# A change to a kernel

A Trainium2 kernel in raw Bass. Each change is traced through the code before it is run; then its result is given, and at the end why.

## The inputs

From the reference program:

~~~python
kernel_name = 'mk_flamingo_gated_d4_seqx_r8_4c2d30'
~~~

The reference program's inputs, by name, type and shape:

~~~text
x: float32 [16, 56, 256]
ctx_512: float32 [16, 1500, 64]
g_xattn: float32 [4]
g_ffn: float32 [4]
L0_xattn_Wq: float32 [256, 256]
L0_xattn_Wkv_expand: float32 [512, 64]
L0_xattn_Wout: float32 [256, 256]
L0_ffn_router_weight: float32 [64, 256]
L0_ffn_router_bias: float32 [64]
L0_ffn_expert_bias: float32 [64, 256]
L1_xattn_Wq: float32 [2048, 256]
L1_xattn_w_kc_q: float32 [16, 128, 192]
L1_xattn_w_kc_kv: float32 [16, 128, 64]
L1_xattn_W_qr: float32 [16, 192, 64]
L1_xattn_W_kr: float32 [16, 64, 64]
L1_xattn_Wo: float32 [256, 2048]
L1_ffn_w_gate: float32 [1024, 256]
L1_ffn_w_up: float32 [1024, 256]
L1_ffn_w_down: float32 [256, 1024]
L2_xattn_Wq: float32 [2048, 256]
L2_xattn_w_kc_q: float32 [16, 128, 192]
L2_xattn_w_kc_kv: float32 [16, 128, 64]
L2_xattn_W_qr: float32 [16, 192, 64]
L2_xattn_W_kr: float32 [16, 64, 64]
L2_xattn_Wo: float32 [256, 2048]
L2_ffn_SU_ug: float32 [256]
L2_ffn_SU_dp: float32 [1024]
L2_ffn_Wscale_ug: float32 [2048]
L2_ffn_Wscale_dp: float32 [256]
L2_ffn_W_up: float32 [1024, 256]
L2_ffn_W_gate: float32 [1024, 256]
L2_ffn_W_down: float32 [256, 1024]
L3_xattn_Wq: float32 [256, 256]
L3_xattn_Wkv_expand: float32 [512, 64]
L3_xattn_Wout: float32 [256, 256]
L3_ffn_router_w: float32 [8, 256]
L3_ffn_w_gate_up: float32 [8, 256, 1024]
L3_ffn_w_down: float32 [8, 512, 256]
L3_ffn_shared_gate_up: float32 [256, 1024]
L3_ffn_shared_down: float32 [512, 256]
~~~

## The kernel

This version passes the check below. Parts that the changes do not touch are left out, as marked.

~~~python
from contextlib import ExitStack
import numpy as np
import concourse.bass as bass
from concourse import mybir
F32 = mybir.dt.float32
F32R = mybir.dt.float32r
BF16 = mybir.dt.bfloat16
ACT = mybir.ActivationFunctionType
ALU = mybir.AluOpType
X = mybir.AxisListType.X
B, S, C = 16, 56, 256
T = B * S
TP = 2 * S
NT = T // TP
HALF = T // 2
CC = C // 128
LK, DC = 1500, 64
NH = 16
HP = NH // 2
HD = C // NH
SK = 64
# ... lines 22 to 33 left out
def constants():
# ... lines 35 to 43 left out
    c = {"ident": np.eye(128, dtype=np.float32), "had256": hadamard(256), "had128": hadamard(128)}
# ... lines 45 to 53 left out
    q, k = np.arange(128)[:, None] % 64, np.arange(SK)[None, :]
# ... lines 55 to 64 left out
        self.eng, self.sem, self.n = eng, sem, 0
# ... lines 66 to 79 left out
        at = 0
# ... lines 81 to 88 left out
        return buffer[tuple(slice(0, n) for n in shape)], (at, words)
    def free(self, where):
        self.taken.remove(where)
class Alloc:
    def __init__(self, nc, ctx, stage, arena):
        self.nc, self.ctx, self.stage, self.arena = nc, ctx, stage, arena
    def sb(self, name, shape, dt=F32):
        if self.arena is None:
            return self.ctx.enter_context(self.nc.sbuf_tensor(f"{self.stage}_{name}", shape, dt))
        buffer, where = self.arena.place(f"{self.stage}_{name}", shape, dt)
        self.ctx.callback(self.arena.free, where)
        return buffer
    def ps(self, name, shape, dt=F32):
        return self.ctx.enter_context(self.nc.psum_tensor(f"{self.stage}_{name}", shape, dt))
    def sem(self, name):
        s = self.nc.alloc_semaphore(f"{self.stage}_{name}")
        USED.append(s)
        return s
class Weights:
# ... lines 108 to 115 stand in the diff
        self.loads += [(buffer if part is None else part(buffer), src) for part, src in loads]
        return buffer
# ... lines 118 to 123 stand in the diff
        for dst, src in self.loads:
            sp.dma_start(dst, src).then_inc(self.came, 16)
    def wait(self, engine):
        engine.wait_ge(self.came, 16 * len(self.loads))
class Nothing:
    clear = load = wait = staticmethod(lambda engine: None)
USED = []
def clear_semaphores(nc):
    nc.clear_and_free_semaphores(list(USED))
    USED.clear()
    nc.all_engine_barrier()
class Norm:
    def __init__(self, nc, a, g, turned=None, moments=False):
        self.nc, self.g, self.moments = nc, g, moments
        self.stats_done = a.sem("ln_stats_done")
        self.mv_ready = a.sem("ln_mv_ready")
        self.std = a.sb("ln_std", [TP, NT])
        self.rstd = a.sb("ln_rstd", [TP, NT])
        self.shift = a.sb("ln_shift", [TP, NT])
        self.turned = turned or a.ps("ln_turned", [128, 2, 512])
# ... lines 144 to 172 left out
    def scalar_tile(self, act, t):
        act.wait_ge(self.turned_ready, t + 1)
        act.copy(self.g.xnT[:, :, t * TP:(t + 1) * TP],
                 self.turned[:, t % 2, 0:2 * TP].rearrange("p (c n) -> p c n", c=CC)).then_inc(self.xnT_ready, 1)
# ... lines 177 to 179 left out
    def tensor_tile(self, pe, t):
# ... lines 181 to 184 left out
        for c in range(CC):
            last = pe.transpose(self.turned[:, t % 2, c * TP:(c + 1) * TP],
                                g.xn[:, t, c * 128:(c + 1) * 128], g.ident[0:TP, 0:TP])
# ... lines 188 to 192 left out
        g, at = self.g, slice(t, t + 1)
# ... lines 194 to 204 left out
    dve.wait_ge(stats_done, t + 1)
    return dve.bn_aggr(g.mv[:, t, :], g.stats[:, t, :])
def begin(nc, g, d, ahead):
    with ExitStack() as ctx:
        a = Alloc(nc, ctx, "begin", g.arena)
        came = a.sem("came")
        stats_done = a.sem("stats_done")
        done = a.sem("done")
        raw = a.sb("gates_raw", [128, 8])
        with nc.Block() as block:
            @block.sync
            def _(sp):
                sp.dma_start(g.x[:, :, :], d["x"].rearrange("(t p) c -> p t c", p=TP)).then_inc(came, 16)
                sp.dma_start(g.ident[:, :], d["ident"]).then_inc(came, 16)
                sp.dma_start(raw[:, 0:4], d["g_xattn"].partition_broadcast(128)).then_inc(came, 16)
                sp.dma_start(raw[:, 4:8], d["g_ffn"].partition_broadcast(128)).then_inc(came, 16)
                ahead.load(sp)
                ahead.wait(sp)
# ... lines 223 to 228 stand in the diff
            def _(act):
                act.wait_ge(came, 64)
# ... lines 231 to 238 stand in the diff
    w.headmask = w.put([128, 8], (None, d["headmask"]))
    return w
def causal_attention(nc, g, d, layer, weights, ahead, magnitudes=None, loads=None, loaded=True):
    gate = g.gates[0:TP, layer:layer + 1]
    NP = B // 2
    with ExitStack() as ctx:
        a = Alloc(nc, ctx, f"xattn{layer}", g.arena)
        wq, wkv, wo, ctxT, causal, headmask = weights.wq, weights.wkv, weights.wo, weights.ctxT, weights.causal, weights.headmask
        kT = a.sb("kT", [128, CC, B, SK])
        values = a.sb("values", [128, B, HP, 2, HD])
        qT = a.sb("qT", [128, CC, T + 8])
        if layer:
            keys, sc = a.sb("keys", [128, 8, 8, SK]), a.sb("scores", [128, 3, NH, SK])
        else:
            place = g.q[:, :, :].rearrange("p j t -> p (j t)")
            keys = place[:, 0:64 * SK].rearrange("p (n h k) -> p n h k", n=8, h=8)
            sc = place[:, 64 * SK:64 * SK + 3 * NH * SK].rearrange("p (n h k) -> p n h k", n=3, h=NH)
        mx = a.sb("mx", [128, 2, NH])
        den = a.sb("den", [128, 2, NH])
        wT = a.sb("weightsT", [128, 2, HP, 128])
        oT = a.sb("outT", [128, CC, T]) if layer else g.fold[:, :, :].rearrange("p j n -> p (j n)")[:, 0:CC * T].rearrange("p (c n) -> p c n", c=CC)
# ... lines 260 to 264 left out
        maskb = a.sb("maskb", [128, 8, SK], BF16)
        identb = a.sb("identb", [128, 128], BF16)
        ps_a = a.ps("ps_a", [128, 2, 512])
        ps_s = (ps_a, norm.turned)
        ps_t = a.ps("ps_t", [128, 2, 512])
        ps_o = a.ps("ps_o", [128, 512])
        ps_y = a.ps("ps_y", [128, 512])
# ... lines 272 to 280 left out
        turned = a.sem("turned")
        wT_ready = a.sem("wT_ready")
        o_done = a.sem("o_done")
        o_taken = a.sem("o_taken")
        y_done = a.sem("y_done")
# ... lines 286 to 288 left out
        def take_context(engine, copy, v):
            for n in range(v, KV + VV, 2):
                engine.wait_ge(prod, n + 1)
                if n < KV:
                    c, h = n // 2, n % 2
                    copy(kT[:, c, 8 * h:8 * h + 8, :],
                         ps_a[:, n % 2, :].rearrange("p (b k) -> p b k", k=SK)).then_inc(ctx_taken[v], 1)
                    continue
                if n - v == KV:
                    engine.wait_ge(zeroed, 1)
                b = n - KV
                to = ps_a[:, n % 2, 0:C].rearrange("p (j e k) -> p j e k", j=HP, e=2)
                copy(values[0:64, b, :, 0, :], to[0:64, :, 0, :])
                copy(values[64:128, b, :, 1, :], to[64:128, :, 1, :]).then_inc(ctx_taken[v], 1)
        with nc.Block() as block:
            @block.sync
            def _(sp):
                if not loaded:
                    weights.load(sp)
                if magnitudes is not None:
                    sp.dma_start(lanes[:, :], d["L1_lanes"]).then_inc(lanes_came, 16)
                ahead.load(sp)
                if loads is not None:
                    loads(sp)
                ahead.wait(sp)
            @block.gpsimd
            def _(pool):
                pool.memset(values[:, :, :, :, :], 0.0).then_inc(zeroed, 1)
                pool.memset(qT[:, :, T:T + 8], 0.0).then_inc(zeroed, 1)
                pool.tensor_copy(identb[:, :], g.ident[:, :]).then_inc(zeroed, 1)
                weights.wait(pool)
                pool.tensor_copy(maskb[:, :, :], causal[:, :].unsqueeze(1).to_broadcast([128, 8, SK])).then_inc(zeroed, 1)
                ahead.clear(pool)
                for v in range(2):
                    pool.wait_ge(ctx_taken[v], KV // 2)
                for n in range(2 * B):
                    b, c = n // 2, n % 2
                    if n >= 8:
                        pool.wait_ge(scores_done, (n - 8) // 4 + 1)
                    pool.tensor_tensor(keys[:, n % 8, :, :],
                                       kT[:, c, b, :].unsqueeze(1).to_broadcast([128, 8, SK]),
                                       headmask[:, :].unsqueeze(2).to_broadcast([128, 8, SK]),
                                       ALU.mult).then_inc(keys_ready, 1)
# ... lines 332 to 337 stand in the diff
                        if n >= 2:
                            pe.wait_ge(ctx_taken[n % 2], n // 2)
                        pe.matmul(ps_a[:, n % 2, :], wkv[:, c * 128:(c + 1) * 128],
                                  ctxT[:, 8 * h:8 * h + 8, 0, :], start=True, stop=True).then_inc(prod, 1)
                        n += 1
                for b in range(B):
                    pe.wait_ge(ctx_taken[n % 2], n // 2)
                    pe.matmul(ps_a[:, n % 2, 0:C], ctxT[:, b, :, :], wkv[:, C:2 * C],
                              start=True, stop=True).then_inc(prod, 1)
                    n += 1
                norm.tensor(pe)
                pe.wait_ge(norm.xnT_ready, NT)
                for m in range(CC):
                    for h in range(2):
                        if m:
                            pe.wait_ge(taken, n - KV - VV - 1)
                        else:
                            pe.wait_ge(ctx_taken[n % 2], (KV + VV) // 2)
                        for c in range(CC):
# ... lines 357 to 374 left out
                def output(p):
                    pe.wait_ge(weights_ready, p + 1)
                    for j in range(HP):
                        if j % 4 == 0 and p >= 1:
                            pe.wait_ge(wT_ready, 2 * p)
                        last = pe.transpose(ps_t[:, j // 4, (j % 4) * 128:(j % 4) * 128 + 128],
                                            sc[:, p % 3, 2 * j:2 * j + 2, :], g.ident[:, :])
                        if j % 4 == 3:
                            last.then_inc(turned, 1)
                    pe.wait_ge(wT_ready, 2 * p + 2)
                    if p >= 1:
                        pe.wait_ge(o_taken, p)
                    for e in range(2):
                        for j in range(HP):
                            c, r = j // 4, 32 * (j % 4)
                            last = pe.matmul(ps_o[r:r + 32, c * 128 + e * 64:c * 128 + e * 64 + 64],
                                             values[:, 2 * p + e, j, :, :], wT[:, p % 2, j, e * 64:e * 64 + 64],
                                             start=True, stop=True, tile_position=(0, r))
                    last.then_inc(o_done, 1)
                def project(p):
# ... lines 395 to 397 left out
                    for c in range(CC):
                        last = pe.matmul(ps_y[0:TP, 0:C], oT[:, c, p * TP:(p + 1) * TP], wo[:, c, :],
                                         start=(c == 0), stop=(c == CC - 1))
                    last.then_inc(y_done, 1)
# ... lines 402 to 409 left out
            def _(act):
                take_context(act, act.copy, 0)
# ... lines 412 to 416 left out
                        act.mul(qT[:, m, h * HALF:(h + 1) * HALF], ps_a[:, n % 2, 0:HALF], HD ** -0.5).then_inc(taken, 1)
                        n += 1
                def exp(p):
                    act.wait_ge(shifted, p + 1)
                    act.activation(sc[:, p % 3, :, :], sc[:, p % 3, :, :], ACT.Exp).then_inc(exp_done, 1)
                def take(p):
                    for h in range(2):
                        act.wait_ge(turned, 2 * p + h + 1)
                        if p >= 2 and h == 0:
                            act.wait_ge(o_done, p - 1)
                        act.copy(wT[:, p % 2, 4 * h:4 * h + 4, :],
                                 ps_t[:, h, :].rearrange("p (j n) -> p j n", j=4)).then_inc(wT_ready, 1)
                    act.wait_ge(o_done, p + 1)
                    act.copy(oT[:, :, p * TP:(p + 1) * TP].rearrange("q c (e s) -> q c e s", e=2),
                             ps_o[:, 0:256].rearrange("q (c e s) -> q c e s", c=2, e=2)[:, :, :, 0:S]).then_inc(o_taken, 1)
                for p in range(NP + 2):
                    if p >= 2:
                        take(p - 2)
                    if p < NP:
# ... lines 436 to 441 stand in the diff
                if magnitudes is not None:
                    dve.wait_ge(lanes_came, 16)
                    dve.tensor_reduce(magnitudes, lanes[:, :], X, ALU.add, apply_absolute_value=True).then_inc(lanes_summed, 1)
                def soft(p):
                    u = p % 2
                    dve.wait_ge(scores_done, p + 1)
                    if p >= 3:
                        dve.wait_ge(turned, 2 * p - 4)
                    if p >= 2:
                        dve.wait_ge(weights_ready, p - 1)
                    scores = ps_s[p % 2][:, :, :].rearrange("p c (h k) -> p (c h) k", k=SK)
                    step(dve.tensor_reduce(mx[:, u, :], scores, X, ALU.max))
                    dve.tensor_tensor(sc[:, p % 3, :, :], scores, mx[:, u, :].unsqueeze(2).to_broadcast([128, NH, SK]),
                                      ALU.subtract).then_inc(shifted, 1)
                def normalise(p):
                    u = p % 2
                    dve.wait_ge(exp_done, p + 1)
                    step(dve.tensor_reduce(den[:, u, :], sc[:, p % 3, :, :], X, ALU.add))
                    step(dve.reciprocal(mx[:, u, :], den[:, u, :]))
                    dve.tensor_tensor(sc[:, p % 3, :, :], sc[:, p % 3, :, :],
                                      mx[:, u, :].unsqueeze(2).to_broadcast([128, NH, SK]),
                                      ALU.mult).then_inc(weights_ready, 1)
                def add(p):
                    dve.wait_ge(y_done, p + 1)
                    dve.scalar_tensor_tensor(out=g.x[:, p, :], in0=ps_y[0:TP, 0:C], scalar=gate, in1=g.x[:, p, :],
                                             op0=ALU.mult, op1=ALU.add).then_inc(x_done, 1)
                for p in range(NP + 4):
                    if p >= 4:
                        add(p - 4)
                    if p < NP:
                        soft(p)
                    if 1 <= p <= NP:
                        normalise(p - 1)
def top8_weights(nc, g, d):
# ... lines 476 to 482 stand in the diff
    gate = g.gates[0:TP, 4:5]
    with ExitStack() as ctx:
        a = Alloc(nc, ctx, "ffn0", g.arena)
        rw, bias, eb = weights.rw, weights.bias, weights.eb
        e = a.sb("e", [TP, NT, E])
        rest = a.sb("rest", [TP, NT, E])
        m8 = a.sb("m8", [TP, NT, 8])
# ... lines 490 to 496 stand in the diff
        ps_t = a.ps("ps_t", [128, 2, 512])
        ps_y = a.ps("ps_y", [128, 2, 512])
        logits = a.sem("logits")
        shifted = a.sem("shifted")
        exp_done = a.sem("exp_done")
# ... lines 502 to 507 stand in the diff
        chain = a.sem("dve_chain")
        with nc.Block() as block:
            @block.sync
            def _(sp):
                ahead.load(sp)
                ahead.wait(sp)
# ... lines 514 to 519 stand in the diff
                for t in range(NT):
                    pe.wait_ge(norm.xnT_ready, t + 1)
                    for c in range(CC):
                        last = pe.matmul(ps_l[0:TP, t * E:(t + 1) * E], g.xnT[:, c, t * TP:(t + 1) * TP], rw[:, c, :],
                                         start=(c == 0), stop=(c == CC - 1))
# ... lines 525 to 545 stand in the diff
                step = Chain(dve, chain)
                wide = lambda v: v.unsqueeze(2).to_broadcast([TP, NT, E])
                dve.wait_ge(logits, 1)
                step(dve.tensor_tensor(e[:, :, :], ps_l[0:TP, :].rearrange("p (t e) -> p t e", e=E),
                                       bias[:, :].unsqueeze(1).to_broadcast([TP, NT, E]), ALU.add))
                step(dve.tensor_reduce(mx[:, :], e[:, :, :], X, ALU.max))
                dve.tensor_tensor(e[:, :, :], e[:, :, :], wide(mx[:, :]), ALU.subtract).then_inc(shifted, 1)
                dve.wait_ge(exp_done, 1)
                step(dve.tensor_reduce(den[:, :], e[:, :, :], X, ALU.add))
                step(dve.reciprocal(mx[:, :], den[:, :]))
                for t in range(NT):
                    step(dve.max(m8[:, t, :], e[:, t, :]))
                    step(dve.match_replace(rest[:, t, :], m8[:, t, :], e[:, t, :], 0.0))
                step(dve.tensor_tensor(e[:, :, :], e[:, :, :], rest[:, :, :], ALU.subtract))
                dve.tensor_tensor(e[:, :, :], e[:, :, :], wide(mx[:, :]), ALU.mult).then_inc(w_ready, 1)
                step(dve.tensor_reduce(top[:, :], m8[:, :, :], X, ALU.add))
                step(dve.tensor_tensor(top[:, :], top[:, :], mx[:, :], ALU.mult))
                for t in range(NT):
                    dve.wait_ge(y_done, t + 1)
                    ins = dve.scalar_tensor_tensor(out=y[:, t, :], in0=g.xn[:, t, :], scalar=top[:, t:t + 1],
                                                   in1=ps_y[0:TP, t % 2, 0:C], op0=ALU.mult, op1=ALU.add)
# ... lines 567 to 573 left out
def latent_outputs(a, norm):
    return dict(ps=norm.turned, folded=a.sem("folded"), taken=a.sem("folded_taken"))
def out_weights_tensor(pe, f, wkv, wo):
    for j in range(HP):
        if j >= 2:
            pe.wait_ge(f["taken"], j - 1)
        for e in range(2):
            last = pe.matmul(f["ps"][64 * e:64 * e + 64, j % 2, 0:C], wkv[:, 2 * j + e, :], wo[:, 2 * j + e, :],
                             start=True, stop=True)
        last.then_inc(f["folded"], 1)
def out_weights_scalar(act, f, fold):
    for j in range(HP):
        act.wait_ge(f["folded"], j + 1)
        act.copy(fold[:, j, :], f["ps"][:, j % 2, 0:C]).then_inc(f["taken"], 1)
class LatentFirst:
    THIRD = LK // 3
    MAX_ROWS = 32
    def __init__(self, nc, g, d, layer):
        self.d = d
        self.ctx = ExitStack()
        self.a = a = Alloc(nc, self.ctx, f"latent{layer}", g.arena)
# ... lines 595 to 610 left out
    def part(self, m):
# ... lines 612 to 622 left out
        for to, v, at, n in ((0, 0, 0, DC), (0, 1, DC // 2, DC // 2), (DC // 2, 1, 0, DC // 2)):
# ... lines 624 to 626 left out
        u, at = b % 3, b % 2 * DC
# ... lines 628 to 650 left out
    def rope_product(self, pool, p, m):
        at, x = self.part(m), self.rawT[p % 2]
# ... lines 653 to 656 left out
    def rope_sum(self, pool, p, m):
        at, x = self.part(m), self.rawT[p % 2]
# ... lines 659 to 686 left out
    def high_keys(self, act, p):
# ... lines 688 to 691 left out
        act.copy(self.high[:, :], self.rawT[p % 2][:, 0, :]).then_inc(self.high_ready, 1)
def plain_weights(nc, g, d):
    w = Weights(nc, g, "q1_w")
    both = lambda name, n: [d[name].rearrange("r (j e i) -> r j e i", j=HP, e=2)[:, :, e, :] for e in range(2)]
    w.wqrT = w.put([128, HP, DQ], *((lambda v, e=e: v[64 * e:64 * e + 64, :, :], both("L1_wqrT", DQ)[e]) for e in range(2)))
    w.wkrT = w.put([128, HP, 2, DC], *((lambda v, e=e: v[64 * e:64 * e + 64, :, e, :], both("L1_wkrT", DC)[e]) for e in range(2)))
    w.zeros = [w.wkrT]
    w.wcqT = w.put([DQ // 2, 2, NH, HK], (None, d["L1_wcqT"].rearrange("i (u h k) -> i u h k", u=2, h=NH)))
    w.wq = w.put([128, NH, C], (None, d["L1_wq"].rearrange("k (h n) -> k h n", h=NH)))
    w.wkv = w.put([128, NH, DC], (None, d["L1_wkv"].rearrange("k (h n) -> k h n", h=NH)))
    w.wo = w.put([128, NH, C], (None, d["L1_wo"].rearrange("k (h n) -> k h n", h=NH)))
    return w
def queries_plain(nc, g, d, q, fold, w, first):
    IC = DQ // 2
    with ExitStack() as ctx:
        a = Alloc(nc, ctx, "q1", g.arena)
        wqrT, wkrT, wcqT, wq, wkv, wo = w.wqrT, w.wkrT, w.wcqT, w.wq, w.wkv, w.wo
# ... lines 709 to 715 left out
        ps_y = a.ps("ps_y", [128, 2, 512])
        ps_q = a.ps("ps_q", [128, 2, 512])
        z_done, z_ready, y_done, y_ready, a_done, a_ready, q_done, q_taken = (
            a.sem(n) for n in ("z_done", "z_ready", "y_done", "y_ready", "a_done", "a_ready", "q_done", "q_taken"))
        with nc.Block() as block:
# ... lines 721 to 731 left out
            def _(pe):
# ... lines 733 to 739 left out
                def fold_y(j):
# ... lines 741 to 743 left out
                    for e in range(2):
                        for u in range(2):
                            last = pe.matmul(ps_y[:, j % 2, e * 128:(e + 1) * 128], wcqT[:, u, 2 * j + e, :], z[:, j % 2, u, :, :],
                                             start=(u == 0), stop=(u == 1))
                    last.then_inc(y_done, 1)
# ... lines 749 to 767 left out
                out_weights_tensor(pe, f, wkv, wo)
# ... lines 769 to 780 left out
            def _(act):
                def take_z(j):
                    act.wait_ge(z_done, j + 1)
                    if j >= 2:
                        act.wait_ge(y_done, j - 1)
                    act.copy(z[:, j % 2, :, :, :].rearrange("p u e n -> p (u e n)"), ps_z[0:IC, j % 2, 0:256]).then_inc(z_ready, 1)
                def take_y(j):
                    act.wait_ge(y_done, j + 1)
                    if j >= 2:
                        act.wait_ge(a_done, j - 1)
                    act.copy(y[:, j % 2, :, :, :].rearrange("p u e n -> p (u e n)"), ps_y[:, j % 2, 0:256]).then_inc(y_ready, 1)
                def take_a(j):
                    act.wait_ge(a_done, j + 1)
                    src = ps_q[:, j % 2, :].rearrange("p (c e v n) -> p c e v n", c=CC, e=2, v=2)
                    for e in range(2):
                        last = act.copy(aw[:, j, :, e, :], src[:, :, e, e, :])
# ... lines 797 to 806 left out
                for n in range(2 * HP):
                    j, h = n // 2, n % 2
                    act.wait_ge(q_done, n + 1)
                    act.copy(q[:, j, h * HALF:(h + 1) * HALF], ps_q[:, n % 2, 0:HALF]).then_inc(q_taken, 1)
# ... lines 811 to 815 left out
def roped_weights(nc, g, d):
# ... lines 817 to 819 left out
    w.wqrT = w.put([128, 2, HP, 2, DQ // 2], *((lambda b, e=e, v=v: b[64 * e:64 * e + 64, v, :, e, :], wqr[:, v, :, e, :])
                                               for e in range(2) for v in range(2)))
    w.wkrT = w.put([128, HP, 2, DC], *((lambda b, e=e: b[64 * e:64 * e + 64, :, e, :], wkr[:, :, e, :]) for e in range(2)))
    w.zeros = [w.wqrT, w.wkrT]
    w.wcq = w.put([128, NH, DQ], (None, d["L2_wcq"].rearrange("k (h i) -> k h i", h=NH)))
    w.wq = w.put([128, NH, C], (None, d["L2_wq"].rearrange("k (h n) -> k h n", h=NH)))
    return w
def queries_roped(nc, g, d, q, fold, w, first):
# ... lines 828 to 831 left out
    with ExitStack() as ctx:
# ... lines 833 to 839 left out
        with ExitStack() as folding:
            b = Alloc(nc, folding, "q2_out", g.arena)
            wkv = b.sb("wkv", [128, NH, DC])
# ... lines 843 to 847 left out
        norm = Norm(nc, a, g, turned=ps_q[:, 1, :, :], moments=True)
# ... lines 849 to 852 left out
        with nc.Block() as block:
            @block.sync
            def _(sp):
                sp.dma_start(wkv[:, :, :], d["L2_wkv"].rearrange("k (h n) -> k h n", h=NH)).then_inc(came_o, 16)
# ... lines 857 to 864 left out
            def _(pe):
# ... lines 866 to 888 left out
                out_weights_tensor(pe, f, wkv, wo)
# ... lines 890 to 920 left out
            def _(act):
                for n in range(3 * QUADS):
                    act.wait_ge(z_done, n + 1)
                    act.copy(z[:, n, :, :, :].rearrange("p v e n -> p (v e n)"), ps_q[:, 0, n % 2, 0:256]).then_inc(z_ready, 1)
                for h in range(NH):
                    act.wait_ge(g_done, h + 1)
                    act.copy(G[:, :, :, h * LO:(h + 1) * LO],
# ... lines 928 to 930 left out
                for group in range(2 * QUADS):
# ... lines 932 to 934 left out
                    for bank in range(2):
                        act.wait_ge(q_done, 3 * group + 2 + bank)
                        act.copy(q[:, 2 * k + bank, h * HALF:(h + 1) * HALF], ps_q[:, group % 2, bank, 0:HALF]).then_inc(q_taken, 1)
            @block.vector
            def _(dve):
                norm.vector(dve)
                dve.wait_ge(came_o, 48)
                for n in range(NU):
# ... lines 943 to 945 left out
                    for i, (source, table) in enumerate(((0, 0), (1, 1), (1, 2), (0, 3))):
                        dve.tensor_tensor(ur[:, n % BUF, i, :].rearrange("p (b s) -> p b s", s=S),
                                          ps_g[:, n % 2, source, 0:HALF].rearrange("p (b s) -> p b s", s=S),
                                          rope[:, table, n % 3, :].unsqueeze(1).to_broadcast([128, B // 2, S]),
# ... lines 950 to 971 left out
def latent_attention(nc, g, d, layer, q, n):
# ... lines 973 to 976 left out
    NPAIR = B // 2
# ... lines 978 to 982 left out
    with ExitStack() as ctx:
        a = Alloc(nc, ctx, f"latent{layer}", g.arena)
# ... lines 985 to 995 left out
        w = [nc.alloc_sbuf_tensor_at(f"latent{layer}_w{u}", [KP, G8], F32, offset=g.xnT_at + 4 * G8 * u) for u in range(2)]
        w += [a.sb(f"w{u}", [KP, G8]) for u in range(2, 4)]
        mask = nc.alloc_sbuf_tensor_at(f"latent{layer}_mask", [MAX_ROWS, QTL, 128], F32, offset=g.xn_at)
# ... lines 999 to 1008 left out
        names = ("mask_came", "cleared", "qh_ready", "ql_ready", "max_scores", "max_ready", "max_turned", "row_ready",
                 "scores_done", "exp_done", "av_done", "rec_ready", "o_ready", "out_turned", "out_taken")
        (mask_came, cleared, qh_ready, ql_ready, max_scores, max_ready, max_turned, row_ready,
# ... lines 1012 to 1014 left out
        with nc.Block() as block:
            @block.sync
            def _(sp):
# ... lines 1018 to 1037 left out
                for b in range(B - 1):
                    if b + 2 < B:
                        store_queries(b + 2)
                    store_low_queries(b + 1)
                    if b + 2 < B:
# ... lines 1043 to 1049 left out
            def _(pool):
# ... lines 1051 to 1056 left out
                pool.memset(mx[:, :, :], 0.0).then_inc(cleared, 1)
                pool.memset(val[1][:, :, DC:DC + 1], 1.0).then_inc(cleared, 1)
                pool.wait_ge(cleared, 2)
                for u in range(2):
                    pool.memset(qB[u][64:128, :].bitcast(F32), 0.0).then_inc(cleared, 1)
                pool.memset(kB[2][64:128, :].bitcast(F32), 0.0).then_inc(cleared, 1)
                pool.wait_ge(cleared, 5)
                pool.memset(kB[2][64:64 + MAX_ROWS, :].bitcast(F32), 1.0).then_inc(cleared, 1)
                pool.wait_ge(cleared, 6)
# ... lines 1066 to 1068 left out
                for b in range(B - 1):
                    if b + 2 < B:
# ... lines 1071 to 1082 left out
            def _(pe):
                def score_for_max(b, j, alone=False):
# ... lines 1085 to 1089 left out
                    for m in range(3):
                        last = pe.matmul((spare if alone and j % 2 else psW)[:, m, 0:THIRD], qA[u][:, j * 128:(j + 1) * 128], kA[u][:, n.part(m)],
                                         start=True, stop=True)
                    last.then_inc(max_scores, 1)
                def turn_maxima(b):
                    pe.wait_ge(max_ready, b * QTL + QTL)
                    pe.transpose(psW[0:MAX_ROWS, 0, 0:128], mx[:, b % 2, :], g.ident[:, :]).then_inc(max_turned, 1)
# ... lines 1097 to 1120 left out
                def turn_output(b):
                    pe.wait_ge(o_ready, b + 1)
                    for e in range(2):
                        for at, c, r, many in HALVES[e]:
                            last = pe.transpose(psW[0:DC, e, at:at + many], osb[r:r + many, c, :], g.ident[r:r + many, r:r + many])
                    last.then_inc(out_turned, 1)
                pe.wait_ge(cleared, 6)
# ... lines 1128 to 1130 left out
                for b in range(B):
                    ahead = b + 1 < B
                    for i in range(KT // 2):
# ... lines 1134 to 1139 left out
                        if ahead and i <= 4:
# ... lines 1141 to 1143 left out
                        if ahead and i == 5:
# ... lines 1145 to 1147 left out
                        if ahead and i <= 3:
# ... lines 1149 to 1151 left out
                turn_output(B - 1)
            @block.scalar
            def _(act):
                def high_queries(b):
# ... lines 1156 to 1158 left out
                    act.copy(qh[b % 2][:, :].rearrange("p (j s) -> p j s", s=S), q[:, :, b * S:(b + 1) * S]).then_inc(qh_ready, 1)
                def take_output(b):
                    act.wait_ge(out_turned, b + 1)
                    act.copy(q[0:64, :, b * S:(b + 1) * S], psW[0:DC, 0, 0:GH].rearrange("p (j s) -> p j s", s=S)).then_inc(out_taken, 1)
# ... lines 1163 to 1168 left out
                for b in range(B):
                    for t in range(KT):
# ... lines 1171 to 1173 left out
                        if t == 2 and b + 2 < B:
                            high_queries(b + 2)
                        if t == (3 if b else 9) and b % 2 == 0 and b + 2 < B:
                            n.high_keys(act, b // 2 + 1)
                take_output(B - 1)
            @block.vector
            def _(dve):
# ... lines 1181 to 1183 left out
                def take_maxima(b):
                    dve.wait_ge(max_turned, b + 1)
                    dve.wait_ge(cleared, 6)
# ... lines 1187 to 1199 left out
                dve.wait_ge(cleared, 6)
# ... lines 1201 to 1203 left out
                for b in range(B):
# ... lines 1205 to 1207 left out
                    for j in range(QTL):
                        if b + 1 < B:
                            maximum(b + 1, j)
                    if b + 1 < B:
                        take_maxima(b + 1)
                normalise(B - 1)
                take_output(B - 1)
def latent_output(nc, g, layer, q, fold, ahead):
    gate = g.gates[0:TP, layer:layer + 1]
    with ExitStack() as ctx:
        a = Alloc(nc, ctx, f"out{layer}", g.arena)
        ps = a.ps("ps", [128, 2, 512])
        y_done, x_done, stats_done = a.sem("y_done"), a.sem("x_done"), a.sem("stats_done")
        norm = Norm(nc, a, g)
        with nc.Block() as block:
            @block.sync
            def _(sp):
                ahead.load(sp)
                ahead.wait(sp)
            @block.tensor
            def _(pe):
                for t in range(NT):
# ... lines 1230 to 1234 left out
                    last.then_inc(y_done, 1)
# ... lines 1236 to 1248 left out
            def _(dve):
                for t in range(NT):
                    dve.wait_ge(y_done, t + 1)
# ... lines 1252 to 1257 left out
def latent_layer(nc, g, d, layer, queries, weights, following):
    first = LatentFirst(nc, g, d, layer)
    queries(nc, g, d, g.q, g.fold, weights, first)
    weights.ctx.close()
    latent_attention(nc, g, d, layer, g.q, first)
    ahead = following(nc, g, d)
    latent_output(nc, g, layer, g.q, g.fold, ahead)
    return ahead
# ... lines 1266 to 1275 left out
def ternary_weights(nc, g, d):
    w = Weights(nc, g, "ffn1_w")
    split = lambda m, n: lambda v: v[:, m, :].rearrange("p (c n) -> p c n", c=n)
    w.wf = w.put([128, 3, 2 * FF], *((split(m, n), d[name].rearrange("(c p) n -> p c n", p=128))
                                     for m, (name, n) in enumerate((("L1_gate", CC), ("L1_up", CC), ("L1_down", FF // 128)))))
    w.had256 = w.put([128, CC, C], (None, d["had256"].rearrange("(c p) n -> p c n", p=128)))
    w.had128 = w.put([128, 128], (None, d["had128"]))
    w.part = w.put([48, 3], (None, d["lanes"]))
    return w
def ternary_ffn(nc, g, w, ahead):
    gate = g.gates[0:TP, 5:6]
    NF = FF // 128
    with ExitStack() as ctx:
        a = Alloc(nc, ctx, "ffn1", g.arena)
        wf, had256, had128, part = w.wf, w.had256, w.had128, w.part
# ... lines 1291 to 1312 left out
        ps_t = a.ps("ps_t", [128, 2, 512])
        ps_y = a.ps("ps_y", [128, 2, 512])
        (ready, sums, w_ready, xh_done, xh_taken, xq_ready, xq_turned, xqT_ready, gu_done, silu_done, product_done, h_ready,
         h_turned, hT_ready, y_done, yq_ready, yq_turned, yqT_ready, o_done, x_done, pool_chain, chain) = (
            a.sem(n) for n in ("ready", "sums", "w_ready", "xh_done", "xh_taken", "xq_ready", "xq_turned", "xqT_ready",
                               "gu_done", "silu_done", "product_done", "h_ready", "h_turned", "hT_ready", "y_done", "yq_ready",
                               "yq_turned", "yqT_ready", "o_done", "x_done", "pool_chain", "dve_chain"))
        with nc.Block() as block:
            @block.sync
            def _(sp):
                ahead.load(sp)
                ahead.wait(sp)
            @block.gpsimd
            def _(pool):
                pool.memset(onesm[:, :], 1.0).then_inc(ready, 1)
                pool.tensor_copy(identb[:, :], g.ident[:, :]).then_inc(ready, 1)
                ahead.clear(pool)
# ... lines 1330 to 1335 left out
            def _(pe):
                pe.wait_ge(ready, 3)
                pe.matmul(ps_gu[:, 0, 0:3], onesm[0:48, :], part[:, :], start=True, stop=True).then_inc(sums, 1)
                for t in range(NT):
                    if t >= 2:
                        pe.wait_ge(xh_taken, t - 1)
                    for c in range(CC):
                        last = pe.matmul(ps_y[0:TP, t % 2, 0:C], g.xnT[:, c, t * TP:(t + 1) * TP], had256[:, c, :],
# ... lines 1344 to 1346 left out
                for t in range(NT):
                    if t >= 2:
                        pe.wait_ge(xqT_ready, t - 1)
                    tb = ps_t[:, t % 2, :].bitcast(BF16)
# ... lines 1351 to 1365 left out
                def turn_h(t):
# ... lines 1367 to 1370 left out
                    for k in range(NF):
                        last = pe.transpose(ps_t[:, k // 4, (k % 4) * TP:(k % 4 + 1) * TP], h2[:, t % 2, k * 128:(k + 1) * 128],
                                            g.ident[0:TP, 0:TP])
                    last.then_inc(h_turned, 1)
                def rotate(t):
# ... lines 1376 to 1378 left out
                    for k in range(NF):
                        last = pe.matmul(ps_y[0:TP, k // 4, (k % 4) * 128:(k % 4 + 1) * 128], hT[:, k, :], had128[:, :],
                                         start=True, stop=True)
                    last.then_inc(y_done, 1)
                def turn_quantised(t):
                    pe.wait_ge(yq_ready, t + 1)
                    pe.wait_ge(hT_ready, min(t + 2, NT))
                    tb = ps_t[:, 0, :].bitcast(BF16)
# ... lines 1387 to 1389 left out
                def down(t):
# ... lines 1391 to 1395 left out
                    for k in range(NF):
                        last = pe.matmul(ps_t[0:TP, 1, 0:C], yqT[:, k, :], wb[:, 2, k * C:(k + 1) * C],
# ... lines 1398 to 1410 left out
            def _(act):
                for t in range(NT):
                    act.wait_ge(xh_done, t + 1)
                    act.copy(xh[:, t, :], ps_y[0:TP, t % 2, 0:C]).then_inc(xh_taken, 1)
                for t in range(NT):
                    act.wait_ge(xq_turned, t + 1)
                    act.copy(xqT[:, :, t * TP:(t + 1) * TP],
                             ps_t[:, t % 2, :].bitcast(BF16)[:, 0:2 * TP].rearrange("p (c n) -> p c n", c=CC)).then_inc(xqT_ready, 1)
# ... lines 1419 to 1424 left out
                def take_h(t):
                    act.wait_ge(h_turned, t + 1)
                    if t >= 1:
                        act.wait_ge(y_done, t)
                    act.copy(hT[:, :, :].rearrange("p (u k) n -> p u (k n)", u=2), ps_t[:, :, 0:4 * TP]).then_inc(hT_ready, 1)
                def take_quantised(t):
# ... lines 1431 to 1433 left out
                    act.copy(yqT[:, :, :].rearrange("p k n -> p (k n)"), ps_t[:, 0, :].bitcast(BF16)[:, 0:NF * TP]).then_inc(yqT_ready, 1)
# ... lines 1435 to 1444 left out
            def _(dve):
                step = Chain(dve, chain)
                dve.tensor_scalar(part[:, :], part[:, :], g.magnitudes[:, :], None, ALU.mult).then_inc(ready, 1)
# ... lines 1448 to 1483 left out
                def quantise(t, between):
                    at = slice(t, t + 1)
                    dve.wait_ge(y_done, t + 1)
                    step(dve.tensor_reduce(r2[:, at], ps_y[0:TP, :, :], mybir.AxisListType.XY, ALU.max, apply_absolute_value=True))
# ... lines 1488 to 1490 left out
                    dve.tensor_scalar(wide.rearrange("p (a n) -> p a n", a=2), ps_y[0:TP, :, :], r2[:, at], 127.0,
# ... lines 1492 to 1498 left out
                def add(t):
                    dve.wait_ge(o_done, t + 1)
                    dve.scalar_tensor_tensor(out=g.x[:, t, :], in0=ps_t[0:TP, 1, 0:C], scalar=s2[:, t:t + 1], in1=g.x[:, t, :],
# ... lines 1502 to 1512 left out
def hadamard_weights(nc, g, d):
    w = Weights(nc, g, "ffn2_w")
    chunks = lambda v: v.rearrange("(c p) n -> p c n", p=128)
    w.wd = w.put([128, FF // 128, C], (None, chunks(d["L2_down"])))
    w.had128 = w.put([128, 128], (None, d["had128"]))
    w.had256 = w.put([128, CC, C], (None, chunks(d["had256"])))
    w.su_ug = w.put([128, CC], (None, d["L2_su_ug"]))
    w.su_dp = w.put([128, FF // 128], (None, d["L2_su_dp"]))
    w.sc_ug = w.put([128, 2 * FF // 128], (None, d["L2_sc_ug"]))
    w.sc_dp = w.put([128, C], (None, d["L2_sc_dp"].partition_broadcast(128)))
    w.wu = w.put([128, CC, FF], (None, chunks(d["L2_up"])))
    w.wg = w.put([128, CC, FF], (None, chunks(d["L2_gate"])))
    return w
def hadamard_ffn(nc, g, weights, ahead):
    gate = g.gates[0:TP, 6:7]
    NF = FF // 128
    with ExitStack() as ctx:
        a = Alloc(nc, ctx, "ffn2", g.arena)
        had256, had128, su_ug, su_dp, sc_ug, sc_dp, wu, wg, wd = (
            weights.had256, weights.had128, weights.su_ug, weights.su_dp, weights.sc_ug, weights.sc_dp, weights.wu, weights.wg, weights.wd)
# ... lines 1533 to 1540 left out
        (had_ready, wd_ready, fold_done, fold_ready, xr_done, xr_ready, u_done, g_done, s_ready, h_ready, y_done, x_done,
         pool_chain, chain) = (a.sem(n) for n in ("had_ready", "wd_ready", "fold_done", "fold_ready", "xr_done", "xr_ready",
                                                  "u_done", "g_done", "s_ready", "h_ready", "y_done", "x_done", "pool_chain", "dve_chain"))
        with nc.Block() as block:
            @block.sync
            def _(sp):
                ahead.load(sp)
                ahead.wait(sp)
# ... lines 1549 to 1552 left out
            def _(pe):
# ... lines 1554 to 1579 left out
                for t in range(NT):
# ... lines 1581 to 1585 left out
                    last.then_inc(y_done, 1)
            @block.scalar
            def _(act):
                for n in range(4):
                    m, h = n // 2, n % 2
                    act.wait_ge(xr_done, n + 1)
                    act.copy(xr[:, m, h * HALF:(h + 1) * HALF], ps_u[:, n % 2, 0:HALF]).then_inc(xr_ready, 1)
# ... lines 1593 to 1599 left out
            def _(dve):
# ... lines 1601 to 1616 left out
                for t in range(NT):
                    dve.wait_ge(y_done, t + 1)
# ... lines 1619 to 1621 left out
def experts_weights(nc, g, d):
    w = Weights(nc, g, "ffn3_w")
    w.rw = w.put([128, CC, NE], (None, d["L3_rw"].rearrange("(c p) n -> p c n", p=128)))
    w.later = w.put([128, NE], (None, d["later"]))
    w.before = w.put([TP, TP], (None, d["before"]))
    w.numbers = w.put([1, SLOT_TILES], (None, d["numbers"]))
    w.wsgu = w.put([128, CC, 2 * F3], (None, d["L3_sgu"].rearrange("(c p) n -> p c n", p=128)))
    w.wsdn = w.put([128, F3 // 128, C], (None, d["L3_sdn"].rearrange("(c p) n -> p c n", p=128)))
# ... lines 1630 to 1636 left out
def experts_ffn(nc, g, d, weights, out):
    F4 = F3 // 128
    gate = g.gates[0:TP, 7:8]
    with ExitStack() as ctx:
        a = Alloc(nc, ctx, "ffn3", g.arena)
        rw, later, before, numbers, wsgu, wsdn = weights.rw, weights.later, weights.before, weights.numbers, weights.wsgu, weights.wsdn
# ... lines 1643 to 1667 left out
        ps_t = norm.turned
        (wdn_came, cleared, zero_stored, l_done, top_ready, sg_ready, xs_ready, own_ready, places_done,
         slots_ready, scattered, first_came, rest_came, g_done, u_done, s_ready, h_ready, turned, xT_ready, gate_done, up_done,
         silu_done, inner_ready, inner_turned, innerT_ready, down_done, y_ready, y_stored, o_done, x_done, chain) = (
            a.sem(n) for n in ("wdn_came", "cleared", "zero_stored", "l_done", "top_ready", "sg_ready",
                               "xs_ready", "own_ready", "places_done", "slots_ready", "scattered", "first_came", "rest_came",
                               "g_done", "u_done", "s_ready", "h_ready", "turned", "xT_ready", "gate_done", "up_done", "silu_done",
# ... lines 1675 to 1681 left out
        with nc.Block() as block:
            @block.sync
            def _(sp):
                sp.wait_ge(cleared, 2)
# ... lines 1686 to 1699 left out
            def _(pool):
                pool.memset(ones[:, :], 1.0).then_inc(cleared, 1)
                pool.memset(rows[:, :, :], 0.0).then_inc(cleared, 1)
# ... lines 1703 to 1713 left out
            def _(pe):
# ... lines 1715 to 1733 left out
                pe.wait_ge(cleared, 1)
# ... lines 1735 to 1740 left out
                def turn(j):
# ... lines 1742 to 1744 left out
                    for c in range(CC):
                        last = pe.transpose(ps_t[:, 0, c * 128:(c + 1) * 128], rows[:, j, c * 128:(c + 1) * 128], g.ident[:, :])
                    last.then_inc(turned, 1)
# ... lines 1748 to 1758 left out
                def turn_inner(j):
# ... lines 1760 to 1762 left out
                    for k in range(F4):
                        last = pe.transpose(ps_t[:, 1, k * 128:(k + 1) * 128], inner[:, j % 2, k * 128:(k + 1) * 128], g.ident[:, :])
# ... lines 1765 to 1798 left out
            def _(act):
# ... lines 1800 to 1808 left out
                def take_turned(j):
                    act.wait_ge(turned, j + 1)
                    if j >= 2:
                        act.wait_ge(up_done, j - 1)
                    act.copy(xT[:, j % 2, :, :], ps_t[:, 0, 0:CC * 128].rearrange("p (c n) -> p c n", c=CC)).then_inc(xT_ready, 1)
                def take_inner(j):
# ... lines 1815 to 1817 left out
                    act.copy(innerT[:, j % 2, :, :], ps_t[:, 1, :].rearrange("p (k n) -> p k n", k=F4)).then_inc(innerT_ready, 1)
# ... lines 1819 to 1830 left out
            def _(dve):
# ... lines 1832 to 1878 left out
                def take_down(j):
                    dve.wait_ge(down_done, j + 1)
                    dve.wait_ge(turned, j + 1)
# ... lines 1882 to 1902 left out
def program(nc, d, out):
    USED.clear()
    with ExitStack() as ctx:
# ... lines 1906 to 1912 left out
        g.ident = a.sb("ident", [128, 128])
# ... lines 1914 to 1918 left out
        with ExitStack() as latent:
# ... lines 1920 to 1925 left out
            ahead = top8_weights(nc, g, d)
            causal_attention(nc, g, d, 0, w, ahead, magnitudes=g.magnitudes[:, :])
            w.ctx.close()
            w, ahead = ahead, plain_weights(nc, g, d)
            top8_ffn(nc, g, w, ahead)
            w.ctx.close()
            w = latent_layer(nc, g, d, 1, queries_plain, ahead, ternary_weights)
            clear_semaphores(nc)
            ahead = roped_weights(nc, g, d)
            ternary_ffn(nc, g, w, ahead)
            w.ctx.close()
            w = latent_layer(nc, g, d, 2, queries_roped, ahead, hadamard_weights)
# ... lines 1938 to 1943 left out
        ahead = experts_weights(nc, g, d)
        causal_attention(nc, g, d, 3, w, ahead, loads=lambda sp: load_experts(g, d, sp), loaded=False)
        w.ctx.close()
        experts_ffn(nc, g, d, ahead, out)
        ahead.ctx.close()
# ... lines 1949 to 1951 left out
def layouts(i):
    f = lambda v: np.ascontiguousarray(v)
    r = {"x": f(i["x"].reshape(T, C)), "g_xattn": f(i["g_xattn"].reshape(1, 4)), "g_ffn": f(i["g_ffn"].reshape(1, 4))}
    first = i["ctx_512"][:, :SK].transpose(2, 0, 1)
    r["ctx_first"] = f(np.stack([first, first], 2).reshape(DC, B * 2 * SK))
    for n in (0, 3):
        r[f"L{n}_wq"] = f(i[f"L{n}_xattn_Wq"].T)
        r[f"L{n}_kv"] = f(i[f"L{n}_xattn_Wkv_expand"].T)
        r[f"L{n}_wo"] = f(i[f"L{n}_xattn_Wout"].T)
    r["L0_rw"] = f(i["L0_ffn_router_weight"].T)
    r["L0_rb"] = f(i["L0_ffn_router_bias"].reshape(1, 64))
    r["L0_eb"] = f(i["L0_ffn_expert_bias"])
    r["ctx_cols"] = f(i["ctx_512"].reshape(B, KP, KT, DC).transpose(0, 3, 2, 1).reshape(B, DC * LK))
    r["ctx"] = f(i["ctx_512"].reshape(B, LK * DC))
    for n in (1, 2):
        w = {k: i[f"L{n}_xattn_{k}"] for k in ("Wq", "w_kc_q", "w_kc_kv", "W_qr", "W_kr", "Wo")}
        r[f"L{n}_wq"] = f(w["Wq"].reshape(NH, HK, C).transpose(1, 0, 2).reshape(HK, NH * C))
        r[f"L{n}_wkrT"] = f(w["W_kr"].transpose(2, 0, 1).reshape(64, NH * DC))
        r[f"L{n}_wkv"] = f(w["w_kc_kv"].transpose(1, 0, 2).reshape(HK, NH * DC))
        r[f"L{n}_wo"] = f(w["Wo"].reshape(C, NH, HK).transpose(2, 1, 0).reshape(HK, NH * C))
# ... lines 1972 to 1989 left out
def kernel(**inputs):
# ... lines 1991 to 1999 left out
    return r.results[0]["out_x"].reshape(B, S, C)
~~~

## The check

Each version is built for the chip and then run in the instruction-level simulator with its race detector on. The run must end, and the outputs must be finite and agree with the reference within bounds. A version can fail by a data race, a semaphore race, a deadlock, NaN or inf, wrong values, a read of memory that it has not written, or a refusal by the build. The simulator fills memory that was never written with NaN and refuses most reads of bytes that still belong to an earlier tile.

## Change 1, to the kernel above

~~~diff
--- before.py
+++ after.py
@@ -108,8 +108,9 @@
     def __init__(self, nc, g, stage):
         self.ctx = ExitStack()
         self.a = Alloc(nc, self.ctx, stage, g.arena)
-        self.loads, self.zeros = [], []
+        self.loads, self.zeros, self.pads = [], [], []
         self.cleared = self.a.sem("cleared")
+        self.padded = self.a.sem("padded")
         self.came = self.a.sem("came")
     def put(self, shape, *loads):
         buffer = self.a.sb("", shape)
@@ -118,6 +119,12 @@
     def clear(self, pool):
         for part in self.zeros:
             pool.memset(part, 0.0).then_inc(self.cleared, 1)
+    def pad(self, engine):
+        for part in self.pads:
+            engine.memset(part, 0.0).then_inc(self.padded, 1)
+    def cleared_all(self, engine):
+        if self.zeros:
+            engine.wait_ge(self.cleared, len(self.zeros))
     def load(self, sp):
         if self.zeros:
             sp.wait_ge(self.cleared, len(self.zeros))
@@ -223,6 +230,7 @@
             @block.vector
             def _(dve):
                 dve.memset(g.eps[:, :], EPS)
+                ahead.pad(dve)
                 for t in range(NT):
                     take_moments(dve, g, t, came, 64, stats_done)
             @block.scalar
@@ -231,8 +239,9 @@
                 act.activation(g.gates[:, :], raw[:, :], ACT.Tanh).then_inc(done, 1)
 def causal_weights(nc, g, d, layer, magnitudes=False):
     w = Weights(nc, g, f"xattn{layer}_w")
-    w.wkv = w.put([DC, 2 * C], (None, d[f"L{layer}_kv"]))
-    w.ctxT = w.put([DC, B, 2, SK], (None, d["ctx_first"].rearrange("d (b e k) -> d b e k", b=B, e=2)))
+    w.wkv = w.put([128, 2 * C], (lambda v: v[0:DC, :], d[f"L{layer}_kv"]))
+    w.ctxT = w.put([128, B, 2, SK], (lambda v: v[0:DC, :, :, :], d["ctx_first"].rearrange("d (b e k) -> d b e k", b=B, e=2)))
+    w.pads = [w.wkv[DC:128, :], w.ctxT[DC:128, :, :, :]]
     w.wq = w.put([128, CC, C], (None, d[f"L{layer}_wq"].rearrange("(c p) n -> p c n", p=128)))
     w.wo = w.put([128, CC, C], (None, d[f"L{layer}_wo"].rearrange("(c p) n -> p c n", p=128)))
     w.causal = w.put([128, SK], (None, d["causal"]))
@@ -332,6 +341,7 @@
             @block.tensor
             def _(pe):
                 weights.wait(pe)
+                pe.wait_ge(weights.padded, len(weights.pads))
                 n = 0
                 for c in range(CC):
                     for h in range(2):
@@ -436,6 +446,8 @@
                         exp(p)
             @block.vector
             def _(dve):
+                if not loaded:
+                    weights.pad(dve)
                 take_context(dve, dve.tensor_copy, 1)
                 norm.vector(dve)
                 step = Chain(dve, chain)
@@ -476,7 +488,8 @@
     w = Weights(nc, g, "ffn0_w")
     w.rw = w.put([128, CC, 64], (None, d["L0_rw"].rearrange("(c p) n -> p c n", p=128)))
     w.bias = w.put([TP, 64], (None, d["L0_rb"].partition_broadcast(TP)))
-    w.eb = w.put([64, C], (None, d["L0_eb"]))
+    w.eb = w.put([128, C], (lambda v: v[0:64, :], d["L0_eb"]))
+    w.pads = [w.eb[64:128, :]]
     return w
 def top8_ffn(nc, g, weights, ahead):
     E = 64
@@ -490,7 +503,7 @@
         mx = a.sb("mx", [TP, NT])
         den = a.sb("den", [TP, NT])
         top = a.sb("top", [TP, NT])
-        wT = a.sb("wT", [E, NT, TP])
+        wT = a.sb("wT", [128, 2, 4 * TP])
         y = a.sb("y", [TP, NT, C])
         norm = Norm(nc, a, g, moments=True)
         ps_l = a.ps("ps_l", [128, 512])
@@ -502,6 +515,7 @@
         w_ready = a.sem("w_ready")
         turned = a.sem("turned")
         wT_ready = a.sem("wT_ready")
+        wT_padded = a.sem("wT_padded")
         y_done = a.sem("y_done")
         y_taken = a.sem("y_taken")
         x_done = a.sem("x_done")
@@ -514,6 +528,9 @@
             @block.gpsimd
             def _(pool):
                 ahead.clear(pool)
+                ahead.cleared_all(pool)
+                weights.pad(pool)
+                pool.memset(wT[E:128, :, :], 0.0).then_inc(wT_padded, 1)
             @block.tensor
             def _(pe):
                 norm.tensor(pe)
@@ -525,21 +542,22 @@
                 last.then_inc(logits, 1)
                 pe.wait_ge(w_ready, 1)
                 for t in range(NT):
-                    if t >= 2:
-                        pe.wait_ge(wT_ready, t - 1)
-                    pe.transpose(ps_t[0:E, t % 2, 0:TP], e[:, t, :], g.ident[0:TP, 0:TP]).then_inc(turned, 1)
-                    pe.wait_ge(wT_ready, t + 1)
+                    pe.transpose(ps_t[0:E, t // 4, t % 4 * TP:(t % 4 + 1) * TP], e[:, t, :], g.ident[0:TP, 0:TP]).then_inc(turned, 1)
+                pe.wait_ge(weights.padded, 1)
+                pe.wait_ge(wT_padded, 1)
+                for t in range(NT):
+                    pe.wait_ge(wT_ready, t // 4 + 1)
                     if t >= 2:
                         pe.wait_ge(y_taken, t - 1)
-                    pe.matmul(ps_y[0:TP, t % 2, 0:C], wT[:, t, :], eb[:, :], start=True, stop=True).then_inc(y_done, 1)
+                    pe.matmul(ps_y[0:TP, t % 2, 0:C], wT[:, t // 4, t % 4 * TP:(t % 4 + 1) * TP], eb[:, :], start=True, stop=True).then_inc(y_done, 1)
             @block.scalar
             def _(act):
                 norm.scalar(act)
                 act.wait_ge(shifted, 1)
                 act.activation(e[:, :, :], e[:, :, :], ACT.Exp).then_inc(exp_done, 1)
-                for t in range(NT):
-                    act.wait_ge(turned, t + 1)
-                    act.copy(wT[:, t, :], ps_t[0:E, t % 2, 0:TP]).then_inc(wT_ready, 1)
+                for half in range(2):
+                    act.wait_ge(turned, 4 * half + 4)
+                    act.copy(wT[0:E, half, :], ps_t[0:E, half, 0:4 * TP]).then_inc(wT_ready, 1)
             @block.vector
             def _(dve):
                 norm.vector(dve)
~~~

### Trace

1. The diff in order.
   - `Weights.__init__`: new list `pads` and new semaphore `padded`, one per weights object.
   - New methods: `pad(engine)` memsets each pad and increments `padded`; `cleared_all(engine)` waits on `cleared`.
   - `begin`, vector: `ahead.pad(dve)` after the `g.eps` memset.
   - `causal_weights`: `wkv` becomes [128, 512] and `ctxT` [128, 16, 2, 64]. Loads go to rows 0:64, pads are rows 64:128.
   - `causal_attention`, tensor: wait `padded >= 2`. Vector: `weights.pad(dve)` if not `loaded`.
   - `top8_weights`: `eb` becomes [128, 256] with pad rows 64:128.
   - `top8_ffn`: `wT` goes from [64, 8, 112] to [128, 2, 448], with new `wT_padded`. The pool gains three lines. PE does 8 transposes into two banks, then 8 matmuls. ACT does two wide copies.

2. Space. The arena buffer is cut by `buffer[tuple(slice(0, n) for n in shape)]` and recorded as `(at, words)`, so it reserves columns whatever the row count. Per partition, `wkv` keeps 2048 bytes, `ctxT` 8192 and `eb` 1024. `wT` was 8*112*4 = 3584 bytes and is 2*448*4 = 3584 now. No growth. PSUM tensors are unchanged.

3. Semaphore supply. Four weights objects are built before the first `clear_semaphores`, and top8 adds `wT_padded`, so five more there. The Trainium skill gives 256 per NeuronCore. The names in that stretch come to roughly 120 to 150, though several lists are left out, so no exact total can be formed. Five more leaves room by that estimate.

4. Does the load still reach the right bytes? `self.loads += [(buffer if part is None else part(buffer), src) ...]` now gives `wkv[0:64, :]`, shape [64, 512], and `ctxT[0:64, :, :, :]`, shape [64, 16, 2, 64]. The source `rearrange("d (b e k) -> d b e k", b=B, e=2)` has that shape, since `ctx_first` is [64, 2048]. The `part` call has the same form as the slices of `wkrT`. Shapes agree.

5. Who writes rows 64:128 for layer 0? `begin` receives `ahead`, and `causal_attention(nc, g, d, 0, w, ahead, ...)` runs with `loaded=True`, so its weights had to be loaded by an earlier block, which is `begin`. The call line is left out. `begin` memsets `wkv[64:128]` and `ctxT[64:128]`, taking `padded` to 2. The DMAs in the same block touch rows 0:64 only, so nothing overlaps. Could `begin` get `Nothing`, which has no `pad`? Then `weights.wait(pe)` in layer 0 would never be satisfied in the passing kernel. That closes it.

6. Could a clear fall between the increment and PE's wait? `padded` enters `USED` alongside `came`, both through `Alloc.sem`. A clear in between would also zero `came`, on which `weights.wait(pe)` depends. PE therefore sees `padded = 2`, and `wait_ge(weights.padded, len(weights.pads))` asks for 2.

7. Layer 3, `loaded=False`. `weights.load(sp)` writes rows 0:64 inside this block. The vector queue starts with two memsets that wait for nothing, so `padded` reaches 2. PE waits for both `came` and `padded` before its first matmul. DVE then enters `take_context`, which waits on `prod >= 2` for n = 1. PE can supply that, because the pads were issued ahead of this wait on the same queue. No cycle. If `begin` had also padded this object the count would be wrong, but layer 3 has its own object and its own semaphore.

8. The matmuls at K = 128. Key product: `wkv[:, c*128:(c+1)*128]` is [128, 128] and `ctxT[:, 8*h:8*h+8, 0, :]` is [128, 512], filling one bank. Value product: `ctxT[:, b, :, :]` is [128, 128] and `wkv[:, 256:512]` is [128, 256]. Rows 64:128 contribute 0*0, so the sum over the 64 real rows is unchanged. Both operands are covered in full by step 4 plus the pads: columns 0:512 and all of b, e, k.

9. top8, pool queue. `ahead` is `plain_weights`, with `zeros = [w.wkrT]`. `ahead.clear(pool)` raises `cleared` to 1, and `cleared_all` waits for 1. The only condition is the pool's own earlier memset, so it ends. SP's `load` waits on the same value, and a wait does not consume it. Then `eb[64:128, :]` gives `padded = 1`, and `wT[64:128, :, :]` gives `wT_padded = 1`. GpSimd writes SBUF here, which is allowed; start partition 64 lies on a quadrant boundary.

10. Are there conflicts with other writers? `eb[0:64]` was loaded during causal attention, whose SP ran `ahead.wait(sp)`. ACT writes `wT[0:64]` and the pool writes `wT[64:128]`, so the rows are disjoint. PE waits `padded >= 1` and `wT_padded >= 1` before any matmul that reads `eb` or `wT`, so every row it reads is written and ordered.

11. Transposes by hand.
    - t = 0: `ps_t[0:64, 0, 0:112]`.
    - t = 3: bank 0, columns 336:448.
    - t = 4: bank 1, columns 0:112.
    - t = 7: bank 1, columns 336:448, ending at byte 1792 of 2048.
    
    Input `e[:, t, :]` is [112, 64], identity is 112 by 112, output [64, 112]: legal. Does a later transpose in the bank disturb an earlier one? The Trainium skill (PSUM page) states that `first_mm` clears bits and not data, and that four transposes packed into one bank are fine because nothing accumulates. The earlier columns survive.

12. Does removing `wait_ge(wT_ready, t - 1)` expose a bank? That wait protected the reuse of slot t % 2. Now each column range is written once. ACT's first copy waits `turned >= 4`, after which PE writes only bank 1 of `ps_t`. The second waits `turned >= 8`, when no transpose remains. The tensor engine page says matmuls complete in program order, so 4 means bank 0 is finished. PE's later writes go to `ps_y`, another tensor. No bank × quadrant is shared at one time.

13. ACT copies: `wT[0:64, half, :]` and `ps_t[0:64, half, 0:448]` are both [64, 448]. All 448 written columns are read and none beyond.

14. Matmul loop. t = 0 and t = 3 need `wT_ready >= 1`; t = 4 and t = 7 need 2; ACT posts exactly 2. The operand at t = 5 is `wT[:, 1, 112:224]`, which is where transpose 5 landed. Output `ps_y[0:112, t % 2, 0:256]` keeps its `y_taken >= t - 1` guard. DVE waits `y_done >= t + 1`. The `y_taken` increment lies in left-out lines that the diff does not alter.

15. Deadlock test across engines. DVE posts `w_ready` before it waits for `y_done`. PE's transposes need only `w_ready`, ACT needs only `turned`, and the pool needs nothing from PE. The dependencies form a line. `e` is read by PE after `w_ready`, and the printed DVE lines never write it again.

16. Weighing. No fault was found in the printed lines. The riskiest new access is PE reading rows 64:128 of `wkv` and `ctxT` in layer 0, whose writes sit a block earlier. `pe.wait_ge(weights.padded, len(weights.pads))` closes it. What remains is the left-out program order and the semaphore total. The forecast is that the version passes.

Verdict before the run: it passes the check (chance of passing: 91 in 100).

### Result

The version passed the check.

## Why change 1 passed

A near version failed with a data race:

~~~text
RaceCondition: Serialization hazard (Pool instruction with Q7 core 0 writing SBUF partitions 64-79 then Pool instruction with Q7 core 4 writing SBUF partitions 64-79): the earlier instruction is Pool instruction #43 and engine Pool is only synchronized with Pool instructions through #41 when the current instruction issues; two Q7 cores both reading, or both writing, the same 16 SBUF partitions at the same time can corrupt data and hang the Pool engine (seen on trn2 hardware). Make the Pool engine wait for the earlier instruction's completion before it issues the current one.
Earlier instruction:
[cut]
~~~

From that version to this one:

~~~diff
--- before.py
+++ after.py
@@ -123,4 +123,7 @@
         for part in self.pads:
             engine.memset(part, 0.0).then_inc(self.padded, 1)
+    def cleared_all(self, engine):
+        if self.zeros:
+            engine.wait_ge(self.cleared, len(self.zeros))
     def load(self, sp):
         if self.zeros:
@@ -525,7 +528,8 @@
             @block.gpsimd
             def _(pool):
+                ahead.clear(pool)
+                ahead.cleared_all(pool)
                 weights.pad(pool)
                 pool.memset(wT[E:128, :, :], 0.0).then_inc(wT_padded, 1)
-                ahead.clear(pool)
             @block.tensor
             def _(pe):
~~~

The weak place is the pool queue of `top8_ffn`, where memsets with different start partitions now meet. `ahead.clear(pool)` clears `wkrT` from partition 0, so Q7 core 4 writes partitions 64-79. `weights.pad(pool)` on `w.eb[64:128, :]` and the memset of `wT[E:128, :, :]` start at partition 64, so core 0 writes 64-79.

The rule comes from the message: two cores both writing the same 16 partitions at one time can corrupt data and hang the engine. The buffers need not overlap. The Trainium skill's GPSIMD page adds that consecutive Pool instructions are no barrier between cores.

This version issues the clear first. `ahead.cleared_all(pool)` then waits for `cleared` to reach 1, because `zeros` holds one entry. Only after that do the pads issue. The two pads share start 64, so the same core serves the same partitions in both and needs no wait between them.

The near version had the pads first and the clear last, with no wait. Its message names core 0 and then core 4 on 64-79, which matches a pad followed by the clear. The likely pair is the memset of `wT`, directly before the clear, and the clear. The printed part does not name the buffers.

The trace in hindsight. The forecast was right, but no step closed the risk that the near run shows. Step 9 read `cleared_all` only as a question of whether the wait ends, and took start 64 only as a quadrant boundary. It never compared the cores of the two starts. Step 16 ranked the padded rows of layer 0 as the riskiest access instead.

Step 3's total of semaphores was an estimate over left-out lists. Step 5 inferred the call of `begin`, and step 14 relied on the unseen `y_taken` increment. The pass settles these doubts for the build and the simulator; it settles nothing about the chip.

To carry over. When memsets are added to the Pool queue, compare the start partitions of neighbouring Pool instructions: if different Q7 cores would write the same 16 partitions, look for a wait on the earlier one's completion, even when the buffers are disjoint.
